# A change to a kernel

A Trainium2 kernel in Tile. Each change is traced through the code before it is run; then its result is given, and at the end why.

## The reference

~~~python
import numpy as np
import jax
import jax.numpy as jnp
def _softmax(x, axis=-1):
    return jax.nn.softmax(x, axis=axis)
def _gelu(x):
    return jax.nn.gelu(x, approximate=True)
def _silu(x):
    return jax.nn.silu(x)
def _sigmoid(x):
    return jax.nn.sigmoid(x)
def _layernorm(x, axis=-1, eps=1e-05):
    m = jnp.mean(x, axis=axis, keepdims=True)
    v = jnp.var(x, axis=axis, keepdims=True)
    return (x - m) / jnp.sqrt(v + eps)
def _scatter_add(tgt, idx, src, axis=0):
    return tgt.at[idx].add(src)
def _segment_sum(src, seg, n):
    return jax.ops.segment_sum(src, seg, n)
kernel_name = 'mk_gnn_preln_d1_gnn_r8_3d1fe4'
def setup_inputs(seed: int=0):
    np.random.seed(seed)
    _w = jnp.asarray
    def _rec_inputs():
        import jax
        import jax.numpy as jnp
        _gk = jax.random.key(seed)
        x = -0.0002117 + 1 * jax.random.normal(jax.random.fold_in(_gk, 1), (12500, 256), jnp.float32)
        src = jax.random.randint(jax.random.fold_in(_gk, 2), (200000,), 0, 12500, jnp.int32)
        dst = jax.random.randint(jax.random.fold_in(_gk, 3), (200000,), 0, 12500, jnp.int32)
        _o = jnp.argsort(dst, stable=True)
        src = src[_o]
        dst = dst[_o]
        return (x, src, dst)
    x, src, dst = _rec_inputs()
    def _L0_gnn_setup():
        import jax, jax.numpy as jnp
        import numpy as np
        N = 12500
        D = 256
        E = 37500
        BN_EPS = 1e-05
        def _batchnorm(x, gamma, beta):
            mean = jnp.mean(x, axis=0)
            var = jnp.var(x, axis=0)
            return (x - mean) * jax.lax.rsqrt(var + BN_EPS) * gamma + beta
        key = jax.random.key(seed)
        ks = jax.random.split(key, 8)
        h = jax.random.normal(ks[0], (N, D), dtype=jnp.float32)
        edge_index = jax.random.randint(ks[1], (2, E), 0, N, dtype=jnp.int64)
        W1 = jax.random.normal(ks[2], (D, 2 * D), dtype=jnp.float32) / np.sqrt(D)
        b1 = jnp.zeros((2 * D,), dtype=jnp.float32)
        g1 = jnp.ones((2 * D,), dtype=jnp.float32)
        bt1 = jnp.zeros((2 * D,), dtype=jnp.float32)
        W2 = jax.random.normal(ks[3], (2 * D, D), dtype=jnp.float32) / np.sqrt(2 * D)
        b2 = jnp.zeros((D,), dtype=jnp.float32)
        g2 = jnp.ones((D,), dtype=jnp.float32)
        bt2 = jnp.zeros((D,), dtype=jnp.float32)
        eps_gin = jnp.zeros((), dtype=jnp.float32)
        return {'h': h, 'edge_index': edge_index, 'W1': W1, 'b1': b1, 'g1': g1, 'bt1': bt1, 'W2': W2, 'b2': b2, 'g2': g2, 'bt2': bt2, 'eps_gin': eps_gin}
    _L0_gnn_all = _L0_gnn_setup()
    _L0_gnn_in = {k: v for k, v in _L0_gnn_all.items() if k in ('W1', 'b1', 'g1', 'bt1', 'W2', 'b2', 'g2', 'bt2', 'eps_gin')}
    del _L0_gnn_all
    return {'x': x, 'src': src, 'dst': dst, 'L0_gnn_W1': _L0_gnn_in['W1'], 'L0_gnn_b1': _L0_gnn_in['b1'], 'L0_gnn_g1': _L0_gnn_in['g1'], 'L0_gnn_bt1': _L0_gnn_in['bt1'], 'L0_gnn_W2': _L0_gnn_in['W2'], 'L0_gnn_b2': _L0_gnn_in['b2'], 'L0_gnn_g2': _L0_gnn_in['g2'], 'L0_gnn_bt2': _L0_gnn_in['bt2'], 'L0_gnn_eps_gin': _L0_gnn_in['eps_gin']}
def reference(x, src, dst, L0_gnn_W1, L0_gnn_b1, L0_gnn_g1, L0_gnn_bt1, L0_gnn_W2, L0_gnn_b2, L0_gnn_g2, L0_gnn_bt2, L0_gnn_eps_gin):
    import jax
    import jax.numpy as jnp
    def _L0_gnn_ref(h, edge_index, W1, b1, g1, bt1, W2, b2, g2, bt2, eps_gin):
        import jax, jax.numpy as jnp
        import numpy as np
        N = 12500
        D = 256
        E = 37500
        BN_EPS = 1e-05
        def _batchnorm(x, gamma, beta):
            mean = jnp.mean(x, axis=0)
            var = jnp.var(x, axis=0)
            return (x - mean) * jax.lax.rsqrt(var + BN_EPS) * gamma + beta
        src, dst = (edge_index[0], edge_index[1])
        agg = jax.ops.segment_sum(h[src], dst, num_segments=N)
        z = (1.0 + eps_gin) * h + agg
        t = jnp.dot(z, W1) + b1
        t = jax.nn.relu(_batchnorm(t, g1, bt1))
        conv_out = jnp.dot(t, W2) + b2
        out = jax.nn.relu(_batchnorm(conv_out + h, g2, bt2))
        return out
    edge_index = jnp.stack([src, dst])
    h = jnp.maximum(_layernorm(x, axis=-1), 0.0)
    x = x + _L0_gnn_ref(h, edge_index, L0_gnn_W1, L0_gnn_b1, L0_gnn_g1, L0_gnn_bt1, L0_gnn_W2, L0_gnn_b2, L0_gnn_g2, L0_gnn_bt2, L0_gnn_eps_gin)
    return x
_drawn_inputs = setup_inputs
def setup_inputs(seed=0):
    import zlib
    import numpy as np
    out = dict(_drawn_inputs(seed))
    spreads = {'L0_gnn_b1': (0.0, 0.8),
     'L0_gnn_g1': (1.0, 0.2),
     'L0_gnn_bt1': (0.0, 0.302),
     'L0_gnn_b2': (0.0, 0.8),
     'L0_gnn_g2': (1.0, 0.2),
     'L0_gnn_bt2': (0.0, 0.1)}
    factors = {}
    for name, (base, spread) in spreads.items():
        noise = np.random.default_rng([zlib.crc32(name.encode()), seed]).standard_normal(out[name].shape)
        drawn = base * np.exp(spread * noise) if base else spread * noise
        out[name] = jnp.asarray(drawn.astype(out[name].dtype))
    for name, factor in factors.items():
        out[name] = (out[name] * factor).astype(out[name].dtype)
    return out
~~~

## The kernel

This version passes the check below. Parts that the changes do not touch are left out, as marked.

~~~python
from contextlib import ExitStack
import concourse.bass as bass
import concourse.tile as tile
from concourse import mybir
from concourse._compat import with_exitstack
F32 = mybir.dt.float32
I32 = mybir.dt.int32
U8 = mybir.dt.uint8
AF = mybir.ActivationFunctionType
OP = mybir.AluOpType
PSUM = bass.MemoryType.PSUM
DRAM = bass.MemoryType.DRAM
P = 128
R = 4
EPS = 1e-5
GT = 12
MARGIN = 64
AHEAD = 4
LEAD = 30
EARLY = 2
LOW = 8
LOADS = 16
SP_PACE = (9, 1)
ACT_PACE = (9, 1)
SPARE = 4
XIN = 10
XMORE = 4
SLICES = 8
COPIES = 2
GROUP = 4
GAHEAD = 3
CLOSE = 5
@with_exitstack
def kernel_body(
    ctx: ExitStack,
    tc: tile.TileContext,
    x: bass.AP,
    src: bass.AP,
    dst: bass.AP,
    w1: bass.AP,
    b1: bass.AP,
    g1: bass.AP,
    bt1: bass.AP,
    w2: bass.AP,
    b2: bass.AP,
    g2: bass.AP,
    bt2: bass.AP,
    eps_gin: bass.AP,
    out: bass.AP,
):
    nc = tc.nc
    N, D = x.shape
    E = src.shape[0]
    H = w1.shape[1]
    DC = D // P
    HC = H // P
    CH = P * R
    NCH = -(-N // CH)
    assert N % R == 0 and E // P >= LEAD * GT
    chunks = []
    for g in range(NCH):
        rows = min(CH, N - g * CH)
        chunks.append((g * CH, rows // R))
    NTILE = -(-E // P)
    full_tiles = E // P
    left = E - full_tiles * P
    NG = -(-NTILE // GT)
    assert max(LEAD, NCH) < NG - CLOSE
    STEP = -(-N * P * GT // E)
    WIDE = P + 2 * MARGIN
    NBLK = -(-max(NTILE, NG * GT) // P)
    PU = -(-max(NTILE, NG * GT) // NBLK)
    consts = ctx.enter_context(tc.tile_pool(name="consts", bufs=1))
    dram = ctx.enter_context(tc.tile_pool(name="dram", bufs=1, space=DRAM))
    h_tab = dram.tile([N, D], F32, name="h_tab")
    def move(eng, sb, table, g, store):
        n0, w = chunks[g]
        full = w - w % 16
        for p0, p1 in ((0, full), (full, w)):
            if p0 == p1:
                continue
            side = table[n0 + p0 * R : n0 + p1 * R, :].rearrange("(p c) d -> p c d", c=R)
            if store:
                eng.dma_start(side, sb[p0:p1])
            else:
                eng.dma_start(sb[p0:p1], side)
    jp = consts.tile([P, P], I32, name="jp")
    nc.gpsimd.iota(jp, pattern=[[1, P]], base=0, channel_multiplier=-1)
    ident = consts.tile([P, P], F32, name="ident")
    nc.vector.tensor_scalar(ident, jp, 0.0, None, op0=OP.is_equal)
    ones = consts.tile([P, 1], F32, name="ones")
    nc.vector.memset(ones, 1.0)
    epst = consts.tile([P, 1], F32, name="epst")
    nc.vector.memset(epst, EPS)
    srcT = consts.tile([P, NBLK * P], I32, name="srcT")
    dstT = consts.tile([P, NBLK * P], F32, name="dstT")
    shift = consts.tile([P, NG], F32, name="shift")
    base = consts.tile([P, NG], F32, name="base")
    flag = consts.tile([1, 1], I32, name="flag")
    col_i = consts.tile([P, WIDE], I32, name="col_i")
    row_i = consts.tile([P, 1], I32, name="row_i")
    srcE = consts.tile([P, EARLY * GT], I32, name="srcE")
    lands = [
        (consts.tile([P, LOW, D], F32, name=f"gta{k}"), consts.tile([P, GT - LOW, D], F32, name=f"gtb{k}"))
        for k in range(EARLY)
    ]
    early = [((0, LOW, a), (LOW, GT, b)) for a, b in lands]
    def slots(ga, t, n=1):
        for lo, hi, tile_ in ga:
            if lo <= t < hi:
                assert t + n <= hi
                return tile_[:, t - lo : t - lo + n, :]
    def slot(ga, t):
        return slots(ga, t)[:, 0, :]
    def relative(to):
        nc.vector.tensor_tensor(
            to[:, : NG * GT].rearrange("p (g t) -> p g t", t=GT),
            dstT[:, : NG * GT].rearrange("p (g t) -> p g t", t=GT),
            base.unsqueeze(2).to_broadcast([P, NG, GT]),
            op=OP.subtract,
        )
    gin = consts.tile([P, 1], F32, name="gin")
    gin1 = consts.tile([P, 1], F32, name="gin1")
    w1s = consts.tile([P, DC, H], F32, name="w1s")
    w2s = consts.tile([P, HC, D], F32, name="w2s")
    vec_list = [(b1, HC), (g1, HC), (bt1, HC), (b2, DC), (g2, DC), (bt2, DC)]
    VN = sum(n for _, n in vec_list)
    vrows = consts.tile([VN, P], F32, name="vrows")
    vcols = consts.tile([P, VN], F32, name="vcols")
    vec = []
    at = 0
    for _, n in vec_list:
        vec.append(vcols[:, at : at + n])
        at += n
    b1c, g1c, bt1c, b2c, g2c, bt2c = vec
    with ExitStack() as es:
        raw = es.enter_context(tc.tile_pool(name="raw", bufs=1))
        ps_t = es.enter_context(tc.tile_pool(name="ps_t", bufs=3, space=PSUM))
        ps_v = es.enter_context(tc.tile_pool(name="ps_v", bufs=1, space=PSUM))
        PART = NBLK * P
# ... lines 141 to 143 left out
        ahead = raw.tile([EARLY * GT, P], I32, name="ahead")
        nc.sync.dma_start(ahead, src[: EARLY * GT * P].rearrange("(p e) -> p e", e=P))
        aheadf = raw.tile([EARLY * GT, P], F32, name="aheadf")
        nc.vector.tensor_copy(aheadf, ahead)
        pe = ps_v.tile([P, EARLY * GT], F32, name="pe")
        nc.tensor.transpose(pe, aheadf, ident[: EARLY * GT, : EARLY * GT])
        placed = nc.vector.tensor_copy(srcE, pe)
        with tc.issue_after(placed.ins):
            raws = {}
            for name, arr in (("d", dst), ("s", src)):
                raws[name] = ti = raw.tile([P, PART], I32, name="rawi_" + name)
# ... lines 155 to 160 left out
            if PU < P:
                nc.gpsimd.memset(dstT[:, PU * NBLK :], 0.0)
                nc.gpsimd.memset(srcT[:, PU * NBLK :], 0)
            for name, to in (("d", dstT), ("s", srcT)):
                tf = raw.tile([P, PART], F32, name="rawf_" + name)
                columns = to[:, : PU * NBLK].rearrange("p (q b) -> p b q", b=NBLK)
                for b0 in range(0, NBLK, 4):
                    m = min(4, NBLK - b0)
                    if name == "d":
                        nc.vector.tensor_copy(tf[:PU, b0 * P : (b0 + m) * P], raws[name][:PU, b0 * P : (b0 + m) * P])
                    else:
                        nc.scalar.copy(tf[:PU, b0 * P : (b0 + m) * P], raws[name][:PU, b0 * P : (b0 + m) * P])
                    pt = ps_t.tile([P, 4, P], F32, name="pt")
                    for b in range(m):
                        nc.tensor.transpose(pt[:, b, :PU], tf[:PU, (b0 + b) * P : (b0 + b + 1) * P], ident[:PU, :PU])
                    if name == "d":
                        nc.vector.tensor_copy(columns[:, b0 : b0 + m, :], pt[:, :m, :PU])
                    else:
                        nc.scalar.copy(columns[:, b0 : b0 + m, :], pt[:, :m, :PU])
        first = raw.tile([P, P], F32, name="first")
        nc.gpsimd.memset(first, 0.0)
        nc.gpsimd.memset(first[0:1, :], 1.0)
        pb = ps_v.tile([P, NG], F32, name="pb")
# ... lines 184 to 187 left out
        place = raw.tile([P, NG], I32, name="place")
# ... lines 189 to 191 left out
        for i in range(EARLY):
            for t in reversed(range(GT)):
                nc.gpsimd.indirect_dma_start(
                    out=slot(early[i], t), out_offset=None, in_=x,
                    in_offset=bass.IndirectOffsetOnAxis(ap=srcE[:, i * GT + t : i * GT + t + 1], axis=0),
                )
        nc.vector.tensor_sub(shift, pb, place)
        nc.vector.tensor_copy(base, pb)
        rel = raw.tile([P, NG * GT], F32, name="rel")
        relative(rel)
        below = raw.tile([P, NG * GT], F32, name="below")
        top = raw.tile([P, 3], F32, name="top")
        cnt = raw.tile([P, 6], F32, name="cnt")
        nc.vector.memset(cnt, 0.0)
        ends = raw.tile([P, 2], F32, name="ends")
        for k, end in enumerate((P, 2 * MARGIN + 1)):
            nc.vector.memset(ends[:, k : k + 1], float(1 - end))
        zero = raw.tile([P, 1], F32, name="zero")
        nc.vector.memset(zero, 0.0)
        checks = [(rel, 0, P, full_tiles, 0), (shift, 0, P, NG, 1)]
        if left:
            checks.append((rel, full_tiles, left, 1, 0))
        for k, (v, t0, rows, n, e) in enumerate(checks):
            nc.scalar.activation(
                below[:rows, :n], v[:rows, t0 : t0 + n], AF.Relu, bias=zero[:rows], scale=-1.0,
                accum_out=cnt[:rows, 2 * k : 2 * k + 1],
            )
            nc.vector.reduce_max(top[:rows, k : k + 1], v[:rows, t0 : t0 + n], axis=mybir.AxisListType.X)
            nc.vector.tensor_scalar(
                cnt[:rows, 2 * k + 1 : 2 * k + 2], top[:rows, k : k + 1], ends[:rows, e : e + 1], 0.0,
                op0=OP.add, op1=OP.max,
            )
        pc = ps_v.tile([P, 6], F32, name="pc")
        nc.tensor.matmul(pc[:1, :], lhsT=ones, rhs=cnt, start=True, stop=True)
        both = raw.tile([1, 6], F32, name="both")
        nc.vector.tensor_copy(both, pc[:1, :])
        some = raw.tile([1, 1], F32, name="some")
        nc.vector.reduce_sum(some, both, axis=mybir.AxisListType.X)
        nc.vector.tensor_scalar(flag, some, 1.0, None, op0=OP.min)
        nc.scalar.dma_start(
            gin, bass.AP(tensor=eps_gin.tensor, offset=eps_gin.offset, ap=[[0, P], [1, 1]])
        )
        at = 0
# ... lines 235 to 239 left out
        pv = ps_v.tile([P, VN], F32, name="pv")
        nc.tensor.transpose(pv, vrows, ident[:VN, :VN])
        nc.scalar.copy(vcols, pv)
        nc.vector.tensor_scalar(gin1, gin, 1.0, None, op0=OP.add)
    st1 = consts.tile([P, HC, NCH, 6], F32, name="st1")
    st2 = consts.tile([P, DC, NCH, 6], F32, name="st2")
    mv1 = consts.tile([P, HC, 2], F32, name="mv1")
    mv2 = consts.tile([P, DC, 2], F32, name="mv2")
    def norm(pool, st, mv, count, gamma, beta, bias, tag):
        for f in range(count):
            nc.vector.bn_aggr(mv[:, f, :], st[:, f].rearrange("p g s -> p (g s)"))
        sc = pool.tile([P, count], F32, name="sc" + tag)
        of = pool.tile([P, count], F32, name="of" + tag)
        sd = pool.tile([P, count], F32, name="sd" + tag)
        mean = pool.tile([P, count], F32, name="mean" + tag)
# ... lines 255 to 262 left out
    def layernorm(ln, xt, w, ht):
        st = ln.tile([P, R, 6], F32, name="st")
        mv = ln.tile([P, R, 2], F32, name="mv")
# ... lines 266 to 268 left out
        sd = ln.tile([P, R], F32, name="sd")
        nc.scalar.activation(sd[:w], mv[:w, :, 1], AF.Sqrt, bias=epst[:w])
        rs = ln.tile([P, R], F32, name="rs")
        nc.vector.reciprocal(rs[:w], sd[:w])
        nb = ln.tile([P, R], F32, name="nb")
# ... lines 274 to 280 left out
    def fast():
# ... lines 282 to 285 left out
        def pieces(g):
            whole = sum(rows == P for _, rows in parts[g])
            yield 0, whole, P
            for c, rows in parts[g][whole:]:
                yield c, c + 1, rows
        def carry(eng, sb, table, g, store):
            n0 = chunks[g][0]
            for c0, c1, rows in pieces(g):
                if c0 == c1:
                    continue
                side = table[n0 + c0 * P : n0 + (c1 - 1) * P + rows, :].rearrange("(c p) d -> p c d", p=rows)
                if store:
                    eng.dma_start(side, sb[:rows, c0:c1, :])
                else:
                    eng.dma_start(sb[:rows, c0:c1, :], side)
        with ExitStack() as fs:
            keep = fs.enter_context(tc.tile_pool(name="keep", bufs=1))
            h_cols = dram.tile([NCH, P, DC, CH], F32, name="h_cols")
            t_tab = dram.tile([NCH, P, HC, CH], F32, name="t_tab")
            with ExitStack() as es:
                ln = es.enter_context(tc.tile_pool(name="ln", bufs=2))
                gat = es.enter_context(tc.tile_pool(name="gat", bufs=AHEAD + 1 - EARLY))
                sel = es.enter_context(tc.tile_pool(name="sel", bufs=2))
                zcp = es.enter_context(tc.tile_pool(name="zc", bufs=4))
                tsp = es.enter_context(tc.tile_pool(name="ts", bufs=4))
                ps_i = es.enter_context(tc.tile_pool(name="ps_i", bufs=1, space=PSUM))
                ps_s = es.enter_context(tc.tile_pool(name="ps_s", bufs=3, space=PSUM))
                ps_z = es.enter_context(tc.tile_pool(name="ps_z", bufs=2, space=PSUM))
                ps_t = es.enter_context(tc.tile_pool(name="ps_t2", bufs=2, space=PSUM))
                es.enter_context(tc.manual_schedule())
                col = ps_i.tile([P, WIDE], F32, name="col")
                nc.vector.tensor_copy(col, col_i)
                row = keep.tile([P, 1], F32, name="row")
                nc.vector.tensor_copy(row, row_i)
                relative(dstT)
                nc.vector.tensor_scalar(shift, shift, row, None, op0=OP.add)
                def settle(v, pairs, rows, to, tag):
                    n = 2 * pairs
                    st = sel.tile([P, n, 3], F32, name="st" + tag)
                    for c in reversed(range(0, n, 2)):
                        two = slots(v, c, 2)
                        nc.vector.bn_stats(
                            st[:, c : c + 2, :].rearrange("p c s -> p (c s)"),
                            two.rearrange("p c d -> p d c"),
                        )
                    sd = sel.tile([P, n], F32, name="sd" + tag)
                    nc.scalar.activation(sd, st[:, :, 2], AF.Sqrt, bias=epst, scale=1.0 / D)
                    rs = sel.tile([P, n], F32, name="rs" + tag)
                    nc.vector.reciprocal(rs, sd)
                    nb = sel.tile([P, n], F32, name="nb" + tag)
                    nc.vector.scalar_tensor_tensor(nb, st[:, :, 1], -1.0, rs, op0=OP.mult, op1=OP.mult)
                    for c in reversed(range(rows)):
                        nc.scalar.activation(
                            slot(to, c), slot(v, c), AF.Relu, bias=nb[:, c : c + 1], scale=rs[:, c : c + 1]
                        )
                class Fetcher:
                    def __init__(self, eng, kind, table, pace, begin, end, slots, tag):
                        self.eng, self.kind, self.slots, self.tag, self.begin = eng, kind, slots, tag, begin
                        self.bytes = table.rearrange("n d -> (n d)").bitcast(U8)
                        self.over, self.per = pace
                        self.rows = P * len(slots)
                        self.groups = []
                        while True:
                            g = begin + SPARE + -(-(len(self.groups) + 1) * self.over // self.per)
                            if g >= end:
                                break
                            self.groups.append(g)
                        self.tiles, self.sems, self.sent = {}, {}, 0
                    def numbers(self):
                        self.at = sel.tile([len(self.groups), self.rows], I32, name="at_" + self.tag, bufs=1)
                        for k, g in enumerate(self.groups):
                            at = (g * GT + self.slots[0]) * P
                            nc.sync.dma_start(
                                self.at[k : k + 1, :], src[at : at + self.rows].rearrange("(o e) -> o e", o=1)
                            )
                    def offsets(self):
                        nc.vector.tensor_scalar(self.at, self.at, float(4 * D), None, op0=OP.mult)
                    def step(self, i):
                        upto = (i + 1 - self.begin) * self.rows * self.per // self.over
                        upto = min(upto - upto % LOADS, len(self.groups) * self.rows)
                        while self.sent < upto:
                            self.fetch(*divmod(self.sent, self.rows))
                            self.sent += LOADS
                    def fetch(self, k, b):
                        g = self.groups[k]
                        if b == 0:
                            self.tiles[g] = sel.tile([P, len(self.slots), D], F32, name="one_" + self.tag, bufs=3)
                            self.sems[g] = tc.alloc_semaphore(f"rows_{self.tag}{k}")
                        _, at = nc.values_load_multi_w_load_instructions(
                            self.at[k : k + 1, b : b + LOADS], engines=[self.kind], min_val=0,
                            max_val=(N - 1) * 4 * D,
                            skip_runtime_bounds_check_because="node numbers are below N",
                        )
                        for q, v in enumerate(at, b):
                            d = self.eng.dma_start(
                                self.tiles[g][q % P : q % P + 1, q // P, :].bitcast(U8),
                                self.bytes[bass.ds(v, 4 * D)].rearrange("(o e) -> o e", o=1),
                            )
                            d.then_inc(self.sems[g], 16)
                            tc.no_tile_sem_insts.add(d.ins.name)
                            tc.add_to_no_dep_group(f"{self.tag}{g}", d.ins)
                    def use(self, eng, g):
                        wait = eng.wait_ge(self.sems.pop(g), 16 * self.rows)
                        tc.declare_fence(wait.ins, group=f"{self.tag}{g}")
                        return self.tiles.pop(g)
                sp, act = mybir.EngineType.SP, mybir.EngineType.Activation
                hf = Fetcher(nc.sync, sp, h_tab, SP_PACE, LEAD - AHEAD + 1, NG - 1, (0,), "s")
                af = Fetcher(nc.scalar, act, h_tab, ACT_PACE, LEAD - AHEAD + 1, NG - CLOSE, (1,), "a")
                def alone(i):
                    return {f.slots[0]: f for f in (hf, af) if i in f.groups}
                xts, hts, pcs = {}, {}, {}
                def x_chunk(g):
                    if g >= NCH:
                        return
                    n = chunks[g][1] * R
                    xts[g] = ln.tile([P, R, D], F32, name="xt", bufs=4)
                    if n < CH:
                        nc.vector.memset(xts[g], 0.0)
                    carry(nc.sync, xts[g], x, g, store=False)
                def h_chunk(g):
                    count = len(parts[g])
                    hts[g] = ln.tile([P, R, D], F32, name="ht", bufs=3)
                    settle(((0, R, xts.pop(g)),), -(-count // 2), count, ((0, R, hts[g]),), "c")
                    carry(nc.scalar, hts[g], h_tab, g, store=True)
                    x_chunk(g + 3)
                def turn(g):
                    ht = hts.pop(g)
                    pcs[g] = []
                    for d in range(DC):
                        ph = ps_t.tile([P, CH], F32, name="ph")
                        for c in range(len(parts[g])):
                            nc.tensor.transpose(
                                ph[:, c * P : (c + 1) * P], ht[:, c, d * P : (d + 1) * P], ident
                            )
                        pcs[g].append(ph)
                def turn_out(g):
                    n = chunks[g][1] * R
                    hc = ln.tile([P, DC, CH], F32, name="hc")
                    for d, ph in enumerate(pcs.pop(g)):
                        if d % 2:
                            nc.scalar.copy(hc[:, d, :n], ph[:, :n])
                        else:
                            nc.vector.tensor_copy(hc[:, d, :n], ph[:, :n])
                    nc.sync.dma_start(h_cols[g, :, :, :n], hc[:, :, :n])
                groups = [(t0, min(GT, NTILE - t0)) for t0 in range(0, NTILE, GT)]
                gathered = {i: early[i] for i in range(EARLY)}
                def gather(i):
                    t0, n = groups[i]
                    k = i % (AHEAD + 1)
                    ga = early[k] if k < EARLY else ((0, GT, gat.tile([P, GT, D], F32, name="gt")),)
                    for t in reversed(range(t0, t0 + n)):
                        if t - t0 in alone(i):
                            continue
                        rows = left if t == full_tiles else P
                        nc.gpsimd.indirect_dma_start(
                            out=slot(ga, t - t0)[:rows], out_offset=None, in_=x if i < LEAD else h_tab,
                            in_offset=bass.IndirectOffsetOnAxis(ap=srcT[:rows, t : t + 1], axis=0),
                        )
                    gathered[i] = ga
                def span(i):
                    return STEP * i - MARGIN, STEP * i - MARGIN + WIDE
                def reach(i):
                    lo, hi = span(i)
                    return range(max(lo, 0) // CH, -(-min(hi, N) // CH))
                zc, ohs, summed, zss, ats, placed, slices = {}, {}, {}, {}, {}, {}, {}
                def z_load(c):
                    n = chunks[c][1] * R
                    zc[c] = zcp.tile([P, DC, CH], F32, name="zc")
                    nc.sync.dma_start(zc[c][:, :, :n], h_cols[c, :, :, :n])
                def z_scale(c, own=False):
                    n = chunks[c][1] * R
                    if own:
                        nc.vector.tensor_scalar(zc[c][:, :, :n], zc[c][:, :, :n], gin1, None, op0=OP.mult)
                    else:
                        nc.scalar.activation(zc[c][:, :, :n], zc[c][:, :, :n], AF.Copy, scale=gin1)
                def edges(i):
                    t0, n = groups[i]
                    ohs[i] = sel.tile([P, GT, P], F32, name="oh", bufs=3)
                    nc.vector.tensor_tensor(
                        ohs[i][:, :n, :],
                        col[:, :P].unsqueeze(1).to_broadcast([P, n, P]),
                        dstT[:, t0 : t0 + n].unsqueeze(2).to_broadcast([P, n, P]),
                        op=OP.is_equal,
                    )
                def sums(i, among=()):
                    t0, n = groups[i]
                    ga, oh = gathered.pop(i), ohs.pop(i)
                    ps = ps_s.tile([P, D], F32, name="ps")
                    order = list(reversed(range(n)))
                    own = alone(i)
                    order.sort(key=lambda j: j in own)
                    at = {(k + 1) * n // (len(among) + 1): work for k, work in enumerate(among)}
                    for k, j in enumerate(order):
                        if k in at:
                            at[k]()
                        rows = left if t0 + j == full_tiles else P
                        fetched = own[j].use(nc.tensor, i)[:, 0, :] if j in own else slot(ga, j)
                        nc.tensor.matmul(
                            ps, lhsT=oh[:rows, j, :], rhs=fetched[:rows], start=(j == order[0]), stop=(j == order[-1])
                        )
                    summed[i] = ps
                def hold(i, copy=nc.scalar.copy):
                    zss[i] = sel.tile([P, D], F32, name="zs", bufs=3)
                    copy(zss[i], summed.pop(i))
                def spots(i):
                    ats[i] = sel.tile([P, WIDE], F32, name="at", bufs=3)
                    nc.vector.tensor_scalar(ats[i], col, shift[:, i : i + 1], None, op0=OP.is_equal)
                def put(i):
                    zs, at = zss.pop(i), ats.pop(i)
                    pz = ps_z.tile([P, DC, WIDE], F32, name="pz2")
                    for d in range(DC):
                        nc.tensor.matmul(
                            pz[:, d, :], lhsT=zs[:, d * P : (d + 1) * P], rhs=at, start=True, stop=True
                        )
                    placed[i] = pz
                def add(i):
                    lo, hi = span(i)
                    pz = placed.pop(i)
                    for c in reach(i):
                        a, b = max(lo, c * CH, 0), min(hi, (c + 1) * CH, N)
                        side = zc[c][:, :, a - c * CH : b - c * CH]
                        nc.vector.tensor_add(side, pz[:, :, a - lo : b - lo], side)
                def slice_of(c, f):
                    n = chunks[c][1] * R
                    ph = ps_t.tile([P, CH], F32, name="ph")
                    for d in range(DC):
                        nc.tensor.matmul(
                            ph[:, :n], lhsT=w1s[:, d, f * P : (f + 1) * P],
                            rhs=zc[c][:, d, :n], start=(d == 0), stop=(d == DC - 1),
                        )
                    slices[c, f] = ph
                    if f == HC - 1:
                        del zc[c]
                def take(c, f, copy=nc.scalar.copy):
                    n = chunks[c][1] * R
                    ph = slices.pop((c, f))
                    nc.vector.bn_stats(st1[:, f, c, :], ph[:, :n])
                    ts = tsp.tile([P, CH], F32, name="ts")
                    copy(ts[:, :n], ph[:, :n])
                    nc.scalar.dma_start(t_tab[c, :, f, :n], ts[:, :n])
                def first(c):
                    return min(i for i in range(NG) if c in reach(i))
                def last(c):
                    return max(i for i in range(NG) if c in reach(i))
                for g in range(3):
                    x_chunk(g)
                for i in range(EARLY, min(AHEAD, NG)):
                    gather(i)
                edges(0)
                settle(gathered[0], GT // 2, GT, gathered[0], "g")
                queue, loads, scales, taken = [], {}, {}, []
                for c in range(NCH):
                    k = min(max(first(c) + 1, c + 2), NG - CLOSE - 1)
                    loads.setdefault(k, []).append(c)
                    scales.setdefault(min(max(first(c) + 3, c + 3), NG - CLOSE), []).append(c)
                    assert c + 1 < k <= first(c) + 4 and c < LEAD - AHEAD
                added = whole = 0
                for i in range(NG - CLOSE):
                    before = added
                    gather(i + AHEAD)
                    for k, f in enumerate((hf, af)):
                        if i == hf.begin - 8 + k:
                            f.numbers()
                        if i == hf.begin - 4 + k:
                            f.offsets()
                    if i >= hf.begin:
                        hf.step(i)
                    while added <= i - 4:
                        add(added)
                        added += 1
                    copy = nc.vector.tensor_copy if i > af.begin else nc.scalar.copy
                    for c, f in taken:
                        take(c, f, copy)
# ... lines 559 to 562 left out
                    if i < NCH:
                        h_chunk(i)
                    if i + 1 < LEAD:
                        settle(gathered[i + 1], GT // 2, GT, gathered[i + 1], "g")
                    for c in scales.get(i, ()):
# ... lines 568 to 570 left out
                    def turns():
                        if 0 < i <= NCH:
                            turn(i - 1)
                            turn_out(i - 1)
                    def puts():
                        if i >= 2:
                            put(i - 2)
# ... lines 578 to 582 left out
                    def slice_ups():
                        for c, f in taken:
                            slice_of(c, f)
# ... lines 586 to 624 left out
            late = fs.enter_context(tc.tile_pool(name="late", bufs=1, reuse_waits="tile"))
            yT = [late.tile([P, DC, w * R], F32, name=f"yT{g}") for g, (_, w) in enumerate(chunks)]
            xin = fs.enter_context(tc.tile_pool(name="xin", bufs=XIN, reuse_waits="tile"))
            xrs = {}
            def rows_in(flat, at=0, c=R):
                return flat[:, at : at + c * D].rearrange("p (c d) -> p c d", d=D)
            def by_four(eng, sb, table, g, store):
                if len(parts[g]) < R:
                    carry(eng, sb, table, g, store)
                    return
                side = table[chunks[g][0] : chunks[g][0] + CH, :].rearrange("(p c) d -> p c d", c=R)
                if store:
                    eng.dma_start(side, sb)
                else:
                    eng.dma_start(sb, side)
            fs.enter_context(tc.manual_schedule())
            with tc.tile_pool(name="tin", bufs=SLICES, side="right", reuse_waits="tile") as tin, tc.tile_pool(
                name="ps_y", bufs=4, space=PSUM
            ) as ps_y:
                tis = {}
                def t_load(g):
                    n = chunks[g][1] * R
                    for f in range(HC):
                        tis[g, f] = tin.tile([P, CH], F32, name="ti")
                        nc.sync.dma_start(tis[g, f][:, :n], t_tab[g, :, f, :n])
                def h_load(eng, g):
                    eng.dma_start(yT[g], h_cols[g, :, :, : chunks[g][1] * R])
                def x_load(eng, g, place):
                    xrs[g] = place
                    by_four(eng, place, x, g, store=False)
                places = [xin.tile([P, R, D], F32, name="xr") for _ in range(XIN)]
                places += [lands[k][1] for k in range(EARLY)]
                places += [lands[k][0][:, c : c + R, :] for k in range(EARLY) for c in range(0, LOW, R)]
                places += [rows_in(dstT), rows_in(srcT.bitcast(F32)), rows_in(w1s.rearrange("p a b -> p (a b)"))]
                soon = [(NCH - 1, rows_in(dstT, R * D, len(parts[NCH - 1])))]
                soon = [*enumerate(places)] + soon
# ... lines 661 to 664 left out
                for g in range(NCH):
# ... lines 666 to 675 left out
                    pys = [ps_y.tile([P, CH], F32, name="py") for _ in range(DC)]
# ... lines 677 to 691 left out
            with tc.tile_pool(name="xmore", bufs=XMORE, side="right", reuse_waits="tile") as xmore, tc.tile_pool(
                name="ps_o", bufs=3, space=PSUM
            ) as ps_o:
                got = len(xrs) - 1
                assert got + XMORE + 1 == NCH - 1
                for g in range(got, got + XMORE):
                    x_load(nc.sync, g, xmore.tile([P, R, D], F32, name="xr"))
                x_load(nc.sync, NCH - 2, rows_in(w2s.rearrange("p a b -> p (a b)")))
                for g in range(NCH):
# ... lines 701 to 705 left out
                    po = ps_o.tile([P, R, D], F32, name="po")
                    full = len(parts[g]) == R
                    for c, rows in parts[g]:
                        for d in range(DC):
                            if full:
                                nodes = yT[g][:, d, :].rearrange("p (q c) -> p c q", c=R)[:, c, :]
                            else:
                                nodes = yT[g][:, d, c * P : c * P + rows]
                            nc.tensor.transpose(po[:rows, c, d * P : (d + 1) * P], nodes, ident)
# ... lines 715 to 718 left out
    def general():
        NT = -(-(N + P + 1) // P) * P
        agg = [dram.tile([NT, D], F32, name=f"agg{k}") for k in range(COPIES)]
        with ExitStack() as gs_:
            keep = gs_.enter_context(tc.tile_pool(name="gkeep", bufs=1))
            lower = keep.tile([P, P], F32, name="lower")
            nc.vector.tensor_scalar(lower, jp, 0.0, None, op0=OP.is_le)
            spare_i = keep.tile([P, 1], I32, name="spare_i")
            nc.gpsimd.iota(spare_i, pattern=[[0, 1]], base=N, channel_multiplier=1)
            spare = keep.tile([P, 1], F32, name="spare")
            nc.vector.tensor_copy(spare, spare_i)
            awayT = keep.tile([P, NBLK * P], F32, name="awayT")
            if left:
                full = keep.tile([P, 1], F32, name="full")
# ... lines 733 to 736 left out
            with tc.tile_pool(name="gln", bufs=3) as ln, tc.tile_pool(name="zer", bufs=1) as zp:
                ZW = 10 * D
                zeros = zp.tile([P, ZW], F32, name="zeros")
# ... lines 740 to 751 left out
                for g in range(NCH):
                    w = chunks[g][1]
                    xt = ln.tile([P, R, D], F32, name="gxt")
                    move(nc.sync, xt, x, g, store=False)
                    ht = ln.tile([P, R, D], F32, name="ght")
                    layernorm(ln, xt, w, ht)
                    move(nc.sync, ht, h_tab, g, store=True)
                    hg = ln.tile([P, R, D], F32, name="hg")
                    nc.scalar.activation(hg[:w], ht[:w], AF.Copy, scale=gin1[:w])
                    move(nc.scalar, hg, agg[0], g, store=True)
            with ExitStack() as es:
                ps_row = es.enter_context(tc.tile_pool(name="ps_row", bufs=2, space=PSUM))
                ps_sum = es.enter_context(tc.tile_pool(name="ps_sum", bufs=4, space=PSUM))
                gat = es.enter_context(tc.tile_pool(name="ggat", bufs=(GAHEAD + 2) * GROUP))
                sel = es.enter_context(tc.tile_pool(name="gsel", bufs=3))
                acc = es.enter_context(tc.tile_pool(name="acc", bufs=4))
# ... lines 768 to 770 left out
                def gather(i):
                    t0, n = groups[i]
                    gs = []
                    for t in range(t0, t0 + n):
                        gt = gat.tile([P, D], F32, name="ggt")
                        nc.gpsimd.indirect_dma_start(
                            out=gt, out_offset=None, in_=h_tab,
                            in_offset=bass.IndirectOffsetOnAxis(ap=srcT[:, t : t + 1], axis=0),
                        )
                        gs.append(gt)
                    gathered[i] = gs
                def add_up(i):
                    q, n = groups[i]
                    row = ps_row.tile([P, GROUP, P], F32, name="row")
# ... lines 785 to 788 left out
                    same = sel.tile([P, GROUP, P], F32, name="same")
                    cnt = sel.tile([P, GROUP], F32, name="gcnt")
# ... lines 791 to 795 left out
                    shift = sel.tile([P, GROUP], F32, name="shift")
# ... lines 797 to 799 left out
                    idx = sel.tile([P, GROUP], I32, name="idx", bufs=4)
# ... lines 801 to 803 left out
                    for j0 in range(0, n, 2):
                        m = min(2, n - j0)
                        ps = ps_sum.tile([P, 2, D], F32, name="ps")
# ... lines 807 to 810 left out
                        sm = acc.tile([P, 2, D], F32, name="sm")
                        nc.scalar.copy(sm[:, :m, :], ps[:, :m, :])
                        sums += [sm[:, j, :] for j in range(m)]
                    for j in range(n):
                        nc.gpsimd.indirect_dma_start(
                            out=agg[j % COPIES],
                            out_offset=bass.IndirectOffsetOnAxis(ap=idx[:, j : j + 1], axis=0),
                            in_=sums[j], in_offset=None, compute_op=OP.add,
                        )
                for i in range(min(GAHEAD, len(groups))):
# ... lines 821 to 825 left out
            zT = [keep.tile([P, DC, w * R], F32, name=f"zT{g}") for g, (_, w) in enumerate(chunks)]
            with tc.tile_pool(name="zin", bufs=3) as zin, tc.tile_pool(
                name="gps_z", bufs=2, space=PSUM
            ) as ps_z, tc.tile_pool(name="gps_h", bufs=4, space=PSUM) as ps_h:
                for g in range(NCH):
# ... lines 831 to 833 left out
                    for k in range(COPIES):
                        zt = zin.tile([P, R, D], F32, name=f"zin{k}")
                        move(nc.sync, zt, agg[k], g, store=False)
                        parts.append(zt)
                    for k in range(1, COPIES):
                        nc.vector.tensor_add(parts[0][:w], parts[0][:w], parts[k][:w])
                    pz = ps_z.tile([P, DC, CH], F32, name="gpz")
# ... lines 841 to 847 left out
                    for f in range(HC):
                        ph = ps_h.tile([P, CH], F32, name="gph")
# ... lines 850 to 856 left out
            with tc.tile_pool(name="hin", bufs=3) as hin, tc.tile_pool(name="gtsb", bufs=2) as tsb, tc.tile_pool(
                name="ps_h2", bufs=4, space=PSUM
            ) as ps_h, tc.tile_pool(name="gps_y", bufs=4, space=PSUM) as ps_y:
                for g in range(NCH):
                    w = chunks[g][1]
                    n = w * R
                    hh = hin.tile([P, R, D], F32, name="hh")
                    move(nc.sync, hh, h_tab, g, store=False)
                    tT = tsb.tile([P, HC, CH], F32, name="gtT")
                    for f in range(HC):
                        ph = ps_h.tile([P, CH], F32, name="ph2")
# ... lines 868 to 875 left out
                    for d in range(DC):
                        py = ps_y.tile([P, CH], F32, name="gpy")
                        for f in range(HC):
                            nc.tensor.matmul(
                                py[:, :n], lhsT=w2s[:, f, d * P : (d + 1) * P], rhs=tT[:, f, :n],
                                start=(f == 0), stop=False,
                            )
                        for c in range(R):
                            nc.tensor.matmul(
                                py[:, c * w : (c + 1) * w], lhsT=hh[:w, c, d * P : (d + 1) * P],
                                rhs=ident[:w, :w], start=False, stop=(c == R - 1),
                            )
                        nc.vector.tensor_copy(zT[g][:, d, :], py[:, :n])
                        nc.vector.bn_stats(st2[:, d, g, :], zT[g][:, d, :])
            sc2, of2 = norm(keep, st2, mv2, DC, g2c, bt2c, b2c, "g2")
            with tc.tile_pool(name="gxin", bufs=4) as xin, tc.tile_pool(name="gysb", bufs=3) as ysb, tc.tile_pool(
                name="gps_o", bufs=3, space=PSUM
            ) as ps_o:
                for g in range(NCH):
                    w = chunks[g][1]
                    n = w * R
                    xt = xin.tile([P, R, D], F32, name="gxr")
                    move(nc.sync, xt, x, g, store=False)
                    yr = ysb.tile([P, DC, CH], F32, name="gyr")
                    for d in range(DC):
# ... lines 901 to 903 left out
                    po = ps_o.tile([P, R, D], F32, name="gpo")
# ... lines 905 to 909 left out
                    ot = ysb.tile([P, R, D], F32, name="got")
# ... lines 911 to 917 left out
_INS = [
# ... lines 919 to 921 left out
def kernel(**inputs):
    import numpy as _np
    import concourse.bacc as _bacc
    import concourse.tile as _tile
    from concourse import mybir as _mybir
    from concourse.bass_utils import run_bass_kernel_spmd as _run
    nc = _bacc.Bacc("TRN2", target_bir_lowering=False, num_devices=1)
    arrays, args = {}, []
    for name in _INS:
# ... lines 931 to 934 left out
        args.append(nc.dram_tensor(f"in_{name}_dram", a.shape, _mybir.dt.from_np(a.dtype), kind="ExternalInput").ap())
    shape = tuple(inputs["x"].shape)
    args.append(nc.dram_tensor("out_0_dram", shape, _mybir.dt.float32, kind="ExternalOutput").ap())
# ... lines 938 to 942 left out
~~~

## The check

Each version is built for the chip and then run in the instruction-level simulator with its race detector on. The run must end, and the outputs must be finite and agree with the reference within bounds. A version can fail by a data race, a semaphore race, a deadlock, NaN or inf, wrong values, a read of memory that it has not written, or a refusal by the build. The simulator fills memory that was never written with NaN and refuses most reads of bytes that still belong to an earlier tile. Tile gives a tile its slot at its first write; tiles of one tag take their slots in the order in which the code first writes them, while other ready work may be reordered; a deadlock over slots is found when the kernel is built. The race detector takes semaphore waits and drains, with what follows from them, as order. Queue order serves between TensorE's matmuls and transposes, except in the row-tile case below; on another engine it does not order a compute instruction's write after an earlier compute instruction's read, whatever the distance. It also counts as data races, when nothing orders them, two engines on one PSUM bank and 32-partition quadrant, reads included; two matmuls from different row tiles of one tiling mode into one bank and quadrant; and two Pool instructions in which different Q7 cores both read or both write the same 16 partitions, the cores being counted from each operand's start partition. A wait on an engine's compute instruction covers its earlier compute instructions. Most reads of SBUF or PSUM bytes last written under another tensor's name are refused, padding included.

## Change 1, to the kernel above

~~~diff
--- before.py
+++ after.py
@@ -15,6 +15,7 @@
 EPS = 1e-5
 GT = 12
 MARGIN = 64
+FORMS = {40: "skip", 41: "skip", 50: "stop", 51: "stop", 60: I32, 61: I32, 70: mybir.dt.bfloat16, 71: mybir.dt.bfloat16, 80: U8, 81: U8}
 AHEAD = 4
 LEAD = 30
 EARLY = 2
@@ -437,9 +438,18 @@
                         if t - t0 in alone(i):
                             continue
                         rows = left if t == full_tiles else P
+                        to, table, more = slot(ga, t - t0)[:rows], x if i < LEAD else h_tab, {}
+                        if i in FORMS:
+                            kind = FORMS[i]
+                            if kind == "skip":
+                                more = dict(bounds_check=N - 1, oob_is_err=False)
+                            elif kind == "stop":
+                                more = dict(bounds_check=N - 1)
+                            else:
+                                to, table = to.bitcast(kind), table.bitcast(kind)
                         nc.gpsimd.indirect_dma_start(
-                            out=slot(ga, t - t0)[:rows], out_offset=None, in_=x if i < LEAD else h_tab,
-                            in_offset=bass.IndirectOffsetOnAxis(ap=srcT[:rows, t : t + 1], axis=0),
+                            out=to, out_offset=None, in_=table,
+                            in_offset=bass.IndirectOffsetOnAxis(ap=srcT[:rows, t : t + 1], axis=0), **more,
                         )
                     gathered[i] = ga
                 def span(i):
~~~

### Trace

1. The hunks in order.
 - Hunk 1 adds the module constant `FORMS`: groups 40 and 41 "skip", 50 and 51 "stop", 60 and 61 `I32`, 70 and 71 bfloat16, 80 and 81 `U8`. It uses `I32` and `U8`, which are defined above it.
 - Hunk 2, in `gather(i)` of `fast()`: names the destination `to`, the source `table` and keyword arguments `more`. "skip" and "stop" add `bounds_check=N - 1`, and "skip" adds `oob_is_err=False`. The other kinds bitcast both destination and source.
 - No buffer, pool tag, PSUM bank or semaphore is added. The number of indirect DMAs and their offset operand `srcT[:rows, t : t + 1]` are unchanged.

2. Which groups exist? E = 200000, so NTILE = ceil(200000/128) = 1563, `full_tiles` = 1562 and `left` = 64. NG = ceil(1563/12) = 131. Every key of `FORMS` is below 131, so every form runs. First trip: `gather(2)` and `gather(3)` before the loop find no key, so `to`, `table` and `more = {}` rebuild the old call exactly. Middle trip: loop index 36 calls `gather(40)`, which is the first new form. Last: the short tile is t = 1562, in group 130, which is not a key, so `rows` is 128 in every changed call.

3. Which table do they read? All keys are at least 40 and `LEAD` is 30, so `x if i < LEAD else h_tab` gives `h_tab` for all ten groups. No changed call touches the input `x`.

4. Destination slots. `k = i % (AHEAD + 1)` is i mod 5. Keys 40, 50, 60, 70 and 80 give k = 0; keys 41, 51, 61, 71 and 81 give k = 1. Since `EARLY = 2`, all ten groups land in `early[0]` or `early[1]`, the `gta`/`gtb` tiles of `consts`. The rotating `gt` tag never sees a new form, so the slot order of that tag cannot change. Tile draws the write-after-read edges from the matmuls of group i - 5 to the gathers of group i on these fixed tiles.

5. Does a bitcast hide a write from those edges or from the later read? `slot(ga, t - t0)[:rows]` is a [128, 256] F32 view of one tile, contiguous along the row. Bitcast gives [128, 256] for `I32`, [128, 512] for bfloat16 and [128, 1024] for `U8`: 1024 bytes per partition in each case, at the same address of the same tensor. The kernel already writes a tile this way and reads it as F32: `self.tiles[g][q % P : q % P + 1, q // P, :].bitcast(U8)` is filled and `use(...)[:, 0, :]` goes into the matmul. That path carries its own fence, so it shows only that view and name survive a bitcast. The order for the gathers comes from Tile's access history on the tile's bytes, and the view names the same tile.

6. Does the offset still step one node per index? The offset is on axis 0. `h_tab` is [12500, 256] F32; the views are [12500, 256] int32, [12500, 512] bfloat16 and [12500, 1024] bytes. Axis 0 keeps 12500 rows, each 1024 bytes long in every view. For node 12499, the row begins at element 12499*512 in bfloat16 = byte 12,798,976, and at 12499*1024 = 12,798,976 in bytes, which is also 12499*256*4. All three agree, and the last row ends at byte 12,800,000, the table's end. No access leaves the table.

7. Is `h_tab` bitcast legal on the DRAM side? `table.rearrange("n d -> (n d)").bitcast(U8)` in `Fetcher` already takes a byte view of this very table. The new view differs in keeping two dimensions; the innermost has step 1 and 1024 bytes, divisible by every new element size. `srcT.bitcast(F32)` shows a bitcast straight on a tile.

8. Does a cast appear? Both sides are bitcast to the same `kind`, so the DMA is a plain byte copy. The Trainium skill's DMA page ties casts to the GpSimd path when the dtypes differ; here they do not, and the issuer is GpSimd anyway. That page's warnings about repeated indices concern scatters; a source may repeat, and these calls gather.

9. Element alignment: rows begin at multiples of 1024 bytes, destination slots at multiples of 1024 within the tile. 1, 2 and 4 all divide those, so the alignment rule of the SBUF page holds.

10. Bounds check. `bounds_check=N - 1` is 12499. Indices come from `src`, drawn with `randint(..., 0, 12500)`, so they run from 0 to 12499. No index exceeds 12499, so "skip" skips nothing and "stop" raises nothing. Would skipping leave bytes of group 35 in place? Only for an index above the bound, and none exists. `srcT` columns for t = 480 to 503 and 600 to 623 lie within `src`; zero padding, if reached, would also be legal.

11. Rows fetched apart. `hf.begin` is 30 - 4 + 1 = 27, and the groups are 27 + 4 + 9, 18, 27, ...: 40, 49, 58, 67, 76, 85 and so on, for both fetchers. Group 40 is the only key among them. For it `alone(40)` has slots 0 and 1, and the `continue` stands before the new lines, so ten gathers are issued. `sums` takes slots 0 and 1 from the `one_` tiles, so the stale slots 0 and 1 of `gta0` are not read.

12. Is `h_tab` complete before group 40? NCH = 25, so `h_chunk` stores at loop indices 0 to 24. `gather(30)`, at index 26, reads `h_tab` as plain F32 on the Pool queue and must wait for those stores. Every changed gather follows it on that queue, so even a conservative or a missing edge for the bitcast view leaves the stores ordered before it.

13. Does the bfloat16 view make a NaN? The low half of an F32 word, read as bfloat16, has an all-ones exponent in about 1 of 256 nonzero words. Groups 70 and 71 copy 24*128*256 = 786,432 words, about half nonzero, so such patterns certainly pass through. A same-dtype copy keeps the bits, and no instruction computes on that view: the matmul's `slot(ga, j)` is F32. The value arithmetic therefore sees finite numbers. Whether the simulator tests a DMA's elements in its own dtype is not settled by the printed code; this remains the main residual risk, and the Trainium skill does not say. The int32 and byte views have no NaN patterns.

14. Neighbours and counts. The Pool queue carries the same number of gathers in the same order, each with one completion. No wait is removed, and the fetchers' count `16 * self.rows` is untouched. No tile name is added, so no slot cycle can be new.

15. Weighing. All ten changed groups move the same 1024 bytes per index to the same place, in the same order, with an in-range bound. The riskiest new access is the bfloat16 gather of groups 70 and 71; `to, table = to.bitcast(kind), table.bitcast(kind)` makes it a bit copy, and the consumer reads `slot(ga, j)` as F32. Next come the bounds arguments, harmless at 12499. The expected result is a pass, with a NaN complaint on the way as the likeliest failure and a build refusal second.

Verdict before the run: it passes the check (chance of passing: 66 in 100).

### Result

The version produced NaN or inf.

~~~text
NonfiniteError: h_tab_60 has 63 nan elements, 0.09613037109375% of the runs that the gather moves
~~~

## Trying a fix

Step 13 named it. The 63 NaNs in `h_tab_60` are 0.0961% of 65,536, the 128*512 elements of one bfloat16 gather (`FORMS` 70, 71); about 16,384 nonzero low halves over 256 gives 64. The simulator tests source elements in the view's dtype; an integer 2-byte view keeps the form.

~~~diff
--- before.py
+++ after.py
@@ -16,5 +16,5 @@
 GT = 12
 MARGIN = 64
-FORMS = {40: "skip", 41: "skip", 50: "stop", 51: "stop", 60: I32, 61: I32, 70: mybir.dt.bfloat16, 71: mybir.dt.bfloat16, 80: U8, 81: U8}
+FORMS = {40: "skip", 41: "skip", 50: "stop", 51: "stop", 60: I32, 61: I32, 70: mybir.dt.uint16, 71: mybir.dt.uint16, 80: U8, 81: U8}
 AHEAD = 4
 LEAD = 30
~~~

A uint16 element has no NaN pattern, so the test of the moved runs has nothing to refuse, and source and destination still share one dtype, with 512 elements and 1024 bytes per row. The matmul still reads F32. The build got through with the other forms. What remains is whether uint16 is accepted in this gather, and whether the byte groups 80 and 81, probably hidden behind the first error, run cleanly. Both risks look small. Chance of passing: 91 in 100.

The patched version passed the check.

The run confirms that with `mybir.dt.uint16` in groups 70 and 71 nothing is refused, and that the later byte groups pass too; the patched version was not run on a chip. The patch only quiets the check: the same bytes go to the same places as before. It gives up the bfloat16 dtype of those gathers but keeps a two-byte view.

## Why change 1 failed

The rule that decides the case comes from the message: the simulator tests the elements that a gather moves in the DMA's own dtype, whatever the consumer reads. Before the change every gather moved F32, in which these words are finite.

On a chip the bfloat16 form should do no harm (not run). The Trainium skill's DMA page makes a cast a matter of differing dtypes and the default operation a memcpy; both sides are bfloat16 here.

The trace in hindsight. Step 13 came to the fault and did not follow it. It found the patterns "certainly pass through", then left open "Whether the simulator tests a DMA's elements in its own dtype". Step 15 named the access the riskiest and a NaN complaint the likeliest failure, yet expected a pass because the line "makes it a bit copy" and the consumer reads F32. That argument covers the value in the output, while the check also fails a NaN met on the way.

With the presence of the patterns certain, the step should have weighed the check's "NaN or inf" rule against the access, not only the consumer's dtype: any test in the gather's dtype had to fire.

The recounts of steps 2, 4, 6, 10 and 11 hold. The patched version keeps the "skip", "stop", `I32` and `U8` forms and moves groups 70 and 71 as uint16, and its pass agrees with steps 6 to 10 in the simulator.

To carry over. When a copy is bitcast on both sides to a float type that is not the data's own, count the NaN patterns that the bytes form in that type (for F32 as bfloat16, in the low halves): this simulator tests what a gather moves in the gather's dtype, though the bytes are copied unchanged. Integer views of the same table passed it.
